# A change to a kernel

A Trainium2 kernel in raw Bass. Each change is traced through the code before it is run; then its result is given, and at the end why.

## The inputs

From the reference program:

~~~python
kernel_name = 'mk_gnn_resnorm_d4_gnn_r32_267b1c'
~~~

The reference program's inputs, by name, type and shape:

~~~text
x: float32 [3125, 128]
src: int32 [53125]
dst: int32 [53125]
edge_type_4: int32 [53125]
edge_weight: float32 [53125]
L0_gnn_Wq: float32 [5, 128, 128]
L0_gnn_bq: float32 [5, 128]
L0_gnn_Wk: float32 [5, 128, 128]
L0_gnn_bk: float32 [5, 128]
L0_gnn_Wv: float32 [5, 128, 128]
L0_gnn_bv: float32 [5, 128]
L0_gnn_Ws: float32 [5, 128, 128]
L0_gnn_bs: float32 [5, 128]
L0_gnn_ln_g: float32 [4, 128]
L0_gnn_ln_b: float32 [4, 128]
L1_gnn_W: float32 [4, 128, 128]
L1_gnn_attn: float32 [4, 4, 64]
L2_gnn_W1: float32 [128, 128]
L2_gnn_b1: float32 [128]
L2_gnn_W2: float32 [128, 128]
L2_gnn_b2: float32 [128]
L3_gnn_weight: float32 [128, 128]
L3_gnn_bias: float32 [128]
~~~

## The kernel

This version passes the check below. Parts that the changes do not touch are left out, as marked.

~~~python
import concourse.bass as bass
from concourse import mybir
from contextlib import ExitStack
NEG = -1.0e30
P = 128
N = 3125
D = 128
H = 4
HD = D // H
R = 4
CONVS = 5
EDGES = 53125
TG = 32
QG = TG // 4
GROUPS = -(-EDGES // (P * TG))
T = GROUPS * TG
BW = 512
NB = -(-(N + P) // BW)
NPAD = NB * BW
ROW = H * (TG + 1)
RW = D + 2 * H
NT = NPAD // P
SCALE = 1.0 / float(HD) ** 0.5
EPS = 1.0e-5
# ... lines 25 to 30 stand in the diff
    q_tab = nc.dram_tensor("q_tab", [NPAD, D], f32).ap()
# ... lines 32 to 37 stand in the diff
    def sem(name):
        if name not in sems:
            sems[name] = nc.alloc_semaphore(name)
        return sems[name]
    def recycle():
# ... lines 43 to 45 left out
            if n not in kept:
                del sems[n]
        with nc.Block():
# ... lines 49 to 54 stand in the diff
            skip_runtime_bounds_check_because="a destination is at most N, the one of the padding")
        return v
    with root:
        def gsb(name, shape, dt=f32):
            return root.enter_context(nc.sbuf_tensor(name, shape, dt))
# ... lines 60 to 65 stand in the diff
        ones = gsb("ones", [P, P])
        mean_w = gsb("mean_w", [P, P])
        head_sel = gsb("head_sel", [P, P])
# ... lines 69 to 74 left out
        with ExitStack() as scope:
            def sb(name, shape, dt=f32):
                return scope.enter_context(nc.sbuf_tensor(name, shape, dt))
# ... lines 78 to 80 left out
            first_f = sb("first_f", [P, T])
# ... lines 82 to 91 left out
            with nc.Block() as block:
# ... lines 93 to 105 left out
                def _(act):
                    act.wait_ge(sem("setup_zero"), 1)
                    for tab in sum_tab:
                        for b in range(NB):
                            act.dma_start(tab[b * BW:(b + 1) * BW, :].rearrange("(j p) f -> p j f", p=P),
                                          zero[:, :].unsqueeze(1).to_broadcast([P, 4, D])).then_inc(sem("zeroed"), 16)
                        act.dma_start(tab[NPAD:NPAD + P, :], zero[:, :]).then_inc(sem("zeroed"), 16)
                @block.gpsimd
                def _(pool):
                    nc.gpsimd.iota(iota_i[:, :], pattern=[[1, P]], base=0, channel_multiplier=0)
                    nc.gpsimd.iota(part_i[:, :], pattern=[[0, P]], base=0,
                                   channel_multiplier=1).then_inc(iota_done, 1)
                @block.vector
                def _(dve):
# ... lines 120 to 139 left out
                    dve.wait_ge(in_sem, 16 * (5 + 3 * H + 4))
                    v.tensor_copy(dst_f[:, :], dst_ci[:, :])
                    v.tensor_copy(seg_f[:, :, :], seg_i[:, :, :])
# ... lines 143 to 148 stand in the diff
                        link(v.tensor_tensor(o, blocks(seg_f[:, 0, :], P), blocks(seg_f[:, k, :], P), ALU.not_equal))
                    for o in (rstF, rstB):
                        link(v.tensor_scalar(o[:, :], o[:, :], NEG, None, ALU.mult))
                    for o, a, b in ((blocks(rowrF[:, :], ROW), 2, 3), (blocks(rowrB[:, :], ROW)[:, :, ::-1], 0, 1)):
                        for h in range(H):
                            at = h * (TG + 1) + (1 if a == 2 else 0)
# ... lines 155 to 160 stand in the diff
                          F=many, B=many, rowF=few, rowB=few, CF=few, CB=few, sumF=few, sumB=few,
                          ini_row=([C, 2, P], f32), ini=([P, 2, C], f32), m=([P, P], f32), d=([P, P], f32),
                          ex=([P, P], f32), keep=([P, 2, P], bf16), row_keep=([C, 2, ROW], bf16),
# ... lines 164 to 168 left out
        PIECES = ["tails", "carries", "maxima", "sum_tails", "sum_carries", "weights", "end"]
        LAG = QG + 4
        def linker(dve, tag, C, G, piece):
# ... lines 172 to 176 left out
            def done():
                after = PIECES[PIECES.index(piece) + 1]
# ... lines 179 to 258 left out
            v.tensor_scalar(b["keep"][:, 0, :], rstF[:, ds(g * P, P)], 0.0, None, ALU.is_equal)
            v.tensor_scalar(b["keep"][:, 1, :], rstB[:, ds(g * P, P)], 0.0, None, ALU.is_equal)
# ... lines 261 to 301 left out
            v.tensor_tensor(b["factor"][:, :], b["total"][:, :], b["ini"][:, 0, :], ALU.mult)
# ... lines 303 to 338 left out
            nc.tensor.matmul(pX[:, 128:128 + C], head_sel[:, :], b["factor"][:, :], start=True, stop=True)
            nc.tensor.transpose(pX[:, 0:128], b["ex"][:, :], ident[:, :]).then_inc(sem(tag + "att_turned"), 1)
        def copy_weights(act, b, tag, par, G, pX):
            act.wait_ge(sem(tag + "att_turned"), G + 1)
            nc.scalar.activation(b["attE"][:, par, :, :], pX[:, 0:128].rearrange("p (h t) -> p h t", h=H),
                                 ACT.Copy).then_inc(sem(tag + "attE"), 1)
# ... lines 345 to 365 left out
        def turns_between(pe, b, tag, q, G, pM, pX):
            if q == 1:
                turn_carries(pe, b, tag, G, pM, 1)
            if q == 2:
                turn_sum_tails(pe, b, tag, G, pM)
            if q == 3:
                turn_weights(pe, b, tag, G, pX)
        def shifted(g, q, par, by):
            step, q = divmod(q + by, QG)
            g = g + step if step else g
            if isinstance(g, int) and not 0 <= g < GROUPS:
                return None
            return g, q, par if step % 2 == 0 else 1 - par
# ... lines 379 to 382 left out
        def halved(g, par):
            return (g - par) // 2
        LAST = GROUPS - 1
        def all_turns(eng, turn, tail=LAG):
            def group(g, par):
                for q in range(QG):
                    turn(g, q, par)
# ... lines 390 to 398 left out
        def gather_group(pool, tag, l, g, par, tab, idx_all, idx_now, rows, read="alpha", used="msg"):
# ... lines 400 to 420 left out
            last.then_inc(sem(tag + "taken"), 1)
            dve.wait_ge(sem(tag + "taken"), l * GROUPS + g + 1)
# ... lines 423 to 432 left out
        def conv_project(l, sb, pb):
            w = sb("w", [P, 4 * D])
            bias = sb("bias", [P, 3 * D])
            stage = sb("stage", [P, 2, 4, 3 * D])
            pp = [pb(f"pp{i}", [P, 512]) for i in range(4)]
            loaded, prod, copied = sem("proj_w"), sem("proj_prod"), sem("proj_copied")
# ... lines 439 to 441 left out
            with nc.Block() as block:
# ... lines 443 to 458 left out
                def _(pe):
                    pe.wait_ge(loaded, 32 * (l + 1))
                    for t in range(nt):
                        if t >= 4:
                            pe.wait_ge(copied, l * nt + t - 3)
                        nc.tensor.matmul(pp[t % 4][:, 0:3 * D], xT[:, t * P:(t + 1) * P], w[:, 0:3 * D],
                                         start=True, stop=True).then_inc(prod, 1)
                @block.vector
                def _(dve):
                    dve.wait_ge(loaded, 32 * (l + 1))
                    for t in range(nt):
# ... lines 470 to 474 left out
                        nc.vector.tensor_tensor(stage[:, b % 2, t % 4, :], pp[t % 4][:, 0:3 * D], bias[:, :],
                                                ALU.add).then_inc(copied, 1)
# ... lines 477 to 508 stand in the diff
                            at = bases(sp, g * TG + 4 * q)
                            if not (skip(g) and q < 4):
                                sp.wait_ge(sem(tag + "qx"), n - 3)
                                settle(sp)
# ... lines 513 to 531 stand in the diff
                        pe.wait_ge(sem(f"{tag}qwin{q % 4}"), 64 * ((l * GROUPS + g) * (QG // 4) + q // 4 + 1))
# ... lines 533 to 643 stand in the diff
                        rows_there(dve, l, halved(g, par), par, q)
                        s = par * TG + 4 * q
                        if not (skip(g) and q == 0):
                            dve.wait_ge(sem(tag + "alpha"), n)
                        v.tensor_tensor(prodb[:, :, :], kv[:, s:s + 4, 0:D], pQ[q % 2][:, :, :],
                                        ALU.mult).then_inc(sem(tag + "prod"), 1)
                    def score(g, q, par):
                        dve.wait_ge(sem(tag + "prod"), quad(g, q) + 1)
# ... lines 652 to 695 stand in the diff
                    v.memset(sm["sumB"][:, :, :], 0.0)
# ... lines 697 to 704 stand in the diff
            ps = [pb(f"ns_p{i}", [P, BW]) for i in range(3)]
            pm = [pb(f"ns_m{i}", [P, BW]) for i in range(4)]
            pv = pb("ns_v", [NB, BW])
# ... lines 708 to 715 left out
            with nc.Block() as block:
                @block.sync
                def _(sp):
# ... lines 719 to 723 left out
                    if kind == "last":
                        sp.wait_ge(S_("skip"), o + NB)
# ... lines 726 to 750 left out
                def _(act):
# ... lines 752 to 760 left out
                    if kind == "conv":
                        for b in range(NB):
                            act.wait_ge(S_("cols"), 16 * (l + 1))
                            act.wait_ge(S_("norm"), o + b + 1)
                            a.activation(s[:, blk(b)], h[:, blk(b)], ACT.Gelu, bias=cols[:, 2:3],
                                         scale=cols[:, 1:2]).then_inc(S_("act"), 1)
                @block.vector
                def _(dve):
# ... lines 769 to 783 left out
                    for b in range(NB):
                        dve.wait_ge(S_("spread"), o + b + 1)
                        to = h if kind == "conv" else xT
# ... lines 787 to 791 left out
        def conv_nodes(l, kind, sb, pb, acc, w):
            tag = "n0_"
            v, a = nc.vector, nc.scalar
            def pre(eng, what, ps, S_, o, blk):
                if what == "tensor":
                    for b in range(NB):
                        if b >= 3:
                            eng.wait_ge(S_("sum"), o + b - 2)
                        nc.tensor.matmul(ps[b % 3][:, :], w[:, 3 * D:4 * D], xT[:, blk(b)], start=True,
                                         stop=True).then_inc(S_("skip"), 1)
                elif kind == "last":
                    for b in range(NB):
                        eng.wait_ge(S_("sum"), o + b + 1)
                        a.activation(acc[:, blk(b)], acc[:, blk(b)], ACT.Gelu).then_inc(S_("gelu"), 1)
            def form(dve, h, s, ps, cols, S_, o, blk):
                out_ = acc if kind == "last" else h
                for b in range(NB):
                    dve.wait_ge(S_("skip"), o + b + 1)
# ... lines 810 to 820 left out
            node_stage(tag, l, kind, sb, pb, dict(
                cols=col0[ds(l, 1), :, :].rearrange("l p n -> (l p) n"), pre=pre, form=form))
        def maker(scope, space, suffix):
# ... lines 824 to 830 stand in the diff
                    w = conv_project(l, lambda name, *a: (wide if name == "w" else narrow)(name, *a),
                                     maker(part, nc.psum_tensor, kind))
                with ExitStack() as part:
# ... lines 834 to 836 left out
        def rel_project(sb, pb):
            wcat = sb("wcat", [P, R, RW])
            wt = sb("wt", [P, R, P])
            at = sb("at", [P, R, 2 * H])
# ... lines 841 to 846 left out
            copied, dsts = sem("rp_copied"), sem("rp_dsts")
            stored = [sem("rp_stored0"), sem("rp_stored1")]
            with nc.Block() as block:
                @block.sync
                def _(sp):
                    sp.dma_start(wcat[:, :, 0:D], w1).then_inc(loaded, 16)
                    sp.dma_start(wt[:, :, :], w1T).then_inc(loaded, 16)
                    sp.dma_start(at[:, :, :], a1.rearrange("o r k h -> o r (k h)")).then_inc(loaded, 16)
                    for b in range(NB):
                        sp.wait_ge(copied, 8 * (b + 1))
                        for r in range(R):
                            first = r * NPAD + b * BW
# ... lines 859 to 893 left out
                def _(dve):
                    for b in range(NB):
                        dve.wait_ge(copied, 8 * (b + 1))
                        if b >= 2:
                            dve.wait_ge(stored[b % 2], 80 * (b // 2))
                        v.tensor_copy(ad[:, b % 2, :, :].rearrange("p j (r h) -> p j r h", h=H),
                                      stage[:, b % 2, :, :, D + H:RW]).then_inc(dsts, 1)
        def rel_edges(sb, pb, acc, deg, type_f, mask, last_mask, cuts, idx1):
            tag = "r_"
            rows = sb("rows", [P, 2 * TG, RW])
            S = sb("S", [P, 2 * TG, P])
            minus_rel = sb("minus_rel", [P, 2, TG])
            away = sb("away", [P, 2, 4, P])
            ST = sb("ST", [P, 2, 4, P])
# ... lines 908 to 910 left out
            wide = sb("wide", [P, 2, 4, D])
            msg = sb("msg", [P, 2, 4, D])
# ... lines 913 to 929 left out
                def _(pool):
                    gather_all(pool, lambda g, par: gather_group(pool, tag, 0, g, par, rel_tab, idx1, idx_now, rows))
# ... lines 932 to 948 left out
                    def scores_turn(g, q, par):
                        n = quad(g, q)
                        pe.wait_ge(sem(tag + "S"), n + 1)
                        if not (skip(g) and q == 0):
                            pe.wait_ge(sem(tag + "ST"), n)
                        for j in range(4):
                            last = nc.tensor.transpose(pT[:, j, :], S[:, par * TG + 4 * q + j, :], ident[:, :])
                        last.then_inc(sem(tag + "turned"), 1)
                    def scores(g, q, par):
                        n = quad(g, q)
                        pe.wait_ge(sem(tag + "ST"), n + 1)
# ... lines 960 to 968 left out
                        pe.wait_ge(sem(tag + "msg"), m + 1)
                        if not (skip(g) and q < 2):
                            pe.wait_ge(sem(tag + "acc"), 4 * (m - 1))
# ... lines 972 to 988 left out
                        last.then_inc(sem(tag + "agg"), 1)
# ... lines 990 to 1010 left out
                            act.wait_ge(sem(tag + "taken"), g + 1)
# ... lines 1012 to 1014 left out
                        last.then_inc(sem(tag + "away"), 1)
                        act.wait_ge(sem(tag + "away"), n + 1)
                        if not (isinstance(g, int) and g < 2):
                            act.wait_ge(sem(tag + "agg"), n - 2 * QG + 1)
                        s = par * TG + 4 * q
                        nc.scalar.activation(S[:, s:s + 4, :], away[:, q % 2, :, :], ACT.Relu, bias=ones[:, 0:1],
                                             scale=-1.0).then_inc(sem(tag + "S"), 1)
                    def st_copy(g, q):
                        n = quad(g, q)
                        act.wait_ge(sem(tag + "turned"), n + 1)
                        if not (skip(g) and q < 2):
                            act.wait_ge(sem(tag + "qx"), n - 1)
                        nc.scalar.activation(ST[:, q % 2, :, :], pT[:, :, :], ACT.Copy
                                             ).then_inc(sem(tag + "ST"), 1)
# ... lines 1029 to 1031 left out
                            act.wait_ge(sem(tag + "attE"), g + 1)
                        if not (skip(g) and q < 2):
                            act.wait_ge(sem(tag + "msg"), m - 1)
# ... lines 1035 to 1037 left out
                                             ).then_inc(sem(tag + "wide"), 1)
# ... lines 1039 to 1065 left out
                        dve.wait_ge(sem(tag + "wide"), m + 1)
                        if not (skip(g) and q < 2):
                            dve.wait_ge(sem(tag + "agg"), m - 1)
                        s = par * TG + 4 * q
                        v.tensor_tensor(msg[:, q % 2, :, :], rows[:, s:s + 4, 0:D], wide[:, q % 2, :, :],
                                        ALU.mult).then_inc(sem(tag + "msg"), 1)
                    def take(g, par):
                        v.tensor_scalar(minus_rel[:, par, :], rel[:, ds(g * TG, TG)], -1.0, None, ALU.mult
                                        ).then_inc(sem(tag + "taken"), 1)
# ... lines 1075 to 1077 left out
                            dve.wait_ge(sem(tag + "agg"), m + 1)
                        if not (skip(g) and q == 0 and j == 0):
                            dve.wait_ge(sem(tag + "acc"), 4 * m + j)
                            dve.wait_ge(sem(tag + "deg"), 4 * m + j)
                        win = acc[:, ds(at[j], P)]
                        v.tensor_tensor(win, win, pA[q % 2][:, j, :], ALU.add).then_inc(sem(tag + "acc"), 1)
# ... lines 1084 to 1114 left out
                        dve.wait_ge(sem(tag + "agg"), g * QG + 7 + k)
# ... lines 1116 to 1130 left out
                        dve.wait_ge(sem(tag + "attE"), G + 1)
                        link(v.tensor_tensor(carried[:, :], carried[:, :], pM[:, 128:128 + R], ALU.mult))
                        link(v.tensor_scalar(carried[:, :], carried[:, :], cuts_now[:, 0, :], None, ALU.mult))
                        dve.wait_ge(sem(tag + "acc"), 4 * QG * G)
# ... lines 1135 to 1180 left out
                    dve.wait_ge(sem(tag + "clear"), 1)
# ... lines 1182 to 1194 left out
                def _(sp):
                    sp.dma_start(tc_i[:, :], type_c).then_inc(sem("rt_in"), 16)
                    sp.dma_start(ends_i[:, 0, :], dst_c).then_inc(sem("rt_in"), 16)
                    for k, row in enumerate((first_row, last_row, last_prev)):
                        sp.dma_start(ends_i[:, 1 + k, :], row.to_broadcast([P, T])).then_inc(sem("rt_in"), 16)
                    for h in range(H):
                        sp.dma_start(tr_i[h * TG:(h + 1) * TG, :], type_r).then_inc(sem("rt_in"), 16)
# ... lines 1202 to 1231 left out
                def _(dve):
                    dve.wait_ge(sem("rn_sd"), 2)
                    v.reciprocal(dinv_n[:, :], dinv_n[:, :])
                    v.reciprocal(dinv_f[:, :], dinv_f[:, :])
# ... lines 1236 to 1289 left out
                def _(sp):
                    for b in range(NB):
                        sp.wait_ge(copied, 4 * (b + 1))
                        sp.dma_start(h_tab[b * BW:(b + 1) * BW, :].rearrange("(j p) f -> p j f", p=P),
                                     stage[:, b % 2, :, :]).then_inc(stored[b % 2], 16)
                    sp.wait_ge(stored[0], 16 * ((NB + 1) // 2))
                    sp.wait_ge(stored[1], 16 * (NB // 2))
                @block.tensor
                def _(pe):
                    for t in range(NT):
                        if t >= 4:
                            pe.wait_ge(copied, t - 3)
                        nc.tensor.matmul(pp[t % 4][:, :], x[:, t * P:(t + 1) * P], w[:, :], start=True,
                                         stop=True).then_inc(prod, 1)
# ... lines 1304 to 1315 left out
            S = sb("S", [P, 2, 4, P])
# ... lines 1317 to 1324 left out
                def _(pool):
                    gather_all(pool, lambda g, par: gather_group(pool, tag, 0, g, par, h_tab, src_all, idx_now, rows,
                                                                 "agg", "agg"))
# ... lines 1328 to 1332 left out
                            pe.wait_ge(sem(tag + "S"), n + 1)
                            rows_there(pe, turn, half, par, q)
                            if not (skip(g) and q < 2):
                                pe.wait_ge(sem(tag + "acc"), 4 * (n - 1))
# ... lines 1337 to 1339 left out
                            last.then_inc(sem(tag + "agg"), 1)
# ... lines 1341 to 1349 left out
                            dve.wait_ge(sem(tag + "agg"), quad(g, q) - 1)
# ... lines 1351 to 1354 left out
                        last.then_inc(sem(tag + "S"), 1)
# ... lines 1356 to 1358 left out
                        dve.wait_ge(sem(tag + "agg"), n + 1)
                        for j in range(4):
                            if not (first and j == 0):
                                dve.wait_ge(sem(tag + "acc"), 4 * n + j)
                            win = acc[:, ds(at[j], P)]
                            v.tensor_tensor(win, win, pA[q % 2][:, j, :], ALU.add).then_inc(sem(tag + "acc"), 1)
                    v.memset(acc[:, :], 0.0).then_inc(sem(tag + "clear"), 1)
                    dve.wait_ge(sem(tag + "clear"), 1)
# ... lines 1367 to 1383 left out
                def _(sp):
                    for to, source in pairs:
                        sp.dma_start(to, source).then_inc(sem(tag), 16)
                    sp.wait_ge(sem(tag), 16 * len(pairs))
# ... lines 1388 to 1429 left out
                                def _(pe):
                                    own(pe, xT, ps, S_, blk)
# ... lines 1432 to 1445 left out
                                def _(act):
                                    for b in range(NB):
                                        act.wait_ge(S_("neg"), b + 1)
                                        a.activation(tmp[0][:, blk(b)], tmp[0][:, blk(b)], ACT.Exp).then_inc(S_("exp"), 1)
# ... lines 1450 to 1464 left out
            before = sb("before", [P, P])
# ... lines 1466 to 1529 left out
                            pe.wait_ge(sem(tag + "built"), n + 1)
# ... lines 1531 to 1561 left out
                    def take(g):
                        take_group(dve, tag, 0, g, [(now["rel"][:, :], rel, 1), (now["ew"][:, :], ew, 1),
                                                    (now["src"][:, :], src_f, 1)])
# ... lines 1565 to 1571 left out
                        v.tensor_scalar(Sw[:, q % 2, j, :], iota_row[:, :], now["rel"][:, t:t + 1],
                                        now["ew"][:, t:t + 1], ALU.is_equal, ALU.mult)
# ... lines 1574 to 1576 left out
                            ins.then_inc(sem(tag + "built"), 1)
# ... lines 1578 to 1583 left out
                            dve.wait_ge(sem(tag + "built"), n + 1)
# ... lines 1585 to 1603 left out
                                                   op1=ALU.mult).then_inc(sem(tag + "first"), 1)
                            if nxt:
                                build(*nxt, 2)
                            dve.wait_ge(sem(tag + "first"), n + 1)
# ... lines 1608 to 1628 left out
        def scatter_layer():
            v = nc.vector
            tag = "w_"
            with ExitStack() as keep:
                wide = maker(keep, nc.sbuf_tensor, "_w")
# ... lines 1634 to 1636 left out
                    def _(sp):
                        sp.dma_start(w[:, :], w3).then_inc(sem("w_in"), 16)
                        sp.dma_start(ew[:, :], ew_c).then_inc(sem("w_in"), 16)
                        sp.wait_ge(sem("w_in"), 32)
                        sp.wait_ge(sem("zeroed"), 16 * 8 * (NB + 1))
# ... lines 1642 to 1645 left out
                with ExitStack() as part:
                    sb = maker(part, nc.sbuf_tensor, tag)
                    parts = sb("parts", [P, 2, 8, 4, D])
                    def fetch(eng, S_, tables):
                        for b in range(NB):
                            if b >= 2:
                                eng.wait_ge(S_("summed"), b - 1)
# ... lines 1653 to 1656 left out
                    def pre(eng, what, ps, S_, o, blk):
                        if what != "tensor":
                            return
                        for b in range(NB):
                            eng.wait_ge(S_(f"parts{b % 2}"), 128 * (b // 2 + 1))
                            if b >= 3:
                                eng.wait_ge(S_("z"), 2 * (b - 3) + 1)
# ... lines 1664 to 1668 left out
                    def form(dve, h, s, ps, cols, S_, o, blk):
                        for b in range(NB):
# ... lines 1671 to 1675 left out
                                                   ).then_inc(S_("z"), 1)
                            dve.wait_ge(S_("z"), 2 * b + 2)
# ... lines 1678 to 1683 stand in the diff
        recycle()
        with ExitStack() as scope:
            dinv_f = scope.enter_context(nc.sbuf_tensor("dinv_f", [P, NPAD], f32))
            dinv_n = scope.enter_context(nc.sbuf_tensor("dinv_n", [P, NT], f32))
# ... lines 1688 to 1692 left out
        with nc.Block() as block:
            @block.sync
            def _(sp):
                sp.dma_start(out, xT[:, 0:N]).then_inc(sem("stored"), 16)
                sp.wait_ge(sem("stored"), 16)
_INS = ["xT_in", "src_c", "src_row", "dst_c", "dst_row", "prev_row", "next_row", "first_row", "first_next", "last_row",
        "last_prev", "type_c", "type_r", "ew_c", "w0", "b0", "col0", "w1", "w1T", "a1", "w2", "b2", "w3", "b3"]
def kernel(**inputs):
# ... lines 1701 to 1706 left out
    src = np.concatenate([z["src"], np.zeros(pad, np.int32)])
# ... lines 1708 to 1711 left out
    nxt = np.concatenate([dst[1:], np.full(1, -1, np.int32)])
# ... lines 1713 to 1745 left out
~~~

## The check

Each version is built for the chip and then run in the instruction-level simulator with its race detector on. The run must end, and the outputs must be finite and agree with the reference within bounds. A version can fail by a data race, a semaphore race, a deadlock, NaN or inf, wrong values, a read of memory that it has not written, or a refusal by the build. The simulator fills memory that was never written with NaN and refuses most reads of bytes that still belong to an earlier tile. The race detector takes semaphore waits and drains, with what follows from them, as order. Queue order serves between TensorE's matmuls and transposes, except in the row-tile case below; on another engine it does not order a compute instruction's write after an earlier compute instruction's read, whatever the distance. It also counts as data races, when nothing orders them, two engines on one PSUM bank and 32-partition quadrant, reads included; two matmuls from different row tiles of one tiling mode into one bank and quadrant; and two Pool instructions in which different Q7 cores both read or both write the same 16 partitions, the cores being counted from each operand's start partition. A wait on an engine's compute instruction covers its earlier compute instructions. Most reads of SBUF or PSUM bytes last written under another tensor's name are refused, padding included.

## Change 1, to the kernel above

~~~diff
--- before.py
+++ after.py
@@ -25,6 +25,7 @@
 def gnn_kernel(nc, xT_in, src_c, src_row, dst_c, dst_row, prev_row, next_row, first_row, first_next, last_row,
                last_prev, type_c, type_r, ew_c, w0, b0, col0, w1, w1T, a1, w2, b2, w3, b3, out):
     f32, i32, bf16 = mybir.dt.float32, mybir.dt.int32, mybir.dt.bfloat16
+    u8, f8 = mybir.dt.uint8, mybir.dt.float8e4
     ALU, ACT, AX = mybir.AluOpType, mybir.ActivationFunctionType, mybir.AxisListType
     ds = bass.ds
     kv_tab = nc.dram_tensor("kv_tab", [NPAD, 2 * D], f32).ap()
@@ -32,6 +33,8 @@
     rel_tab = nc.dram_tensor("rel_tab", [R * NPAD, RW], f32).ap()
     adst_tab = nc.dram_tensor("adst_tab", [NPAD, R * H], f32).ap()
     h_tab = nc.dram_tensor("h_tab", [NPAD, D], f32).ap()
+    st_tab = nc.dram_tensor("st_tab", [GROUPS * P, TG * P], u8).ap()
+    s_tab = nc.dram_tensor("s_tab", [GROUPS * P, TG * P], u8).ap()
     sum_tab = [nc.dram_tensor(f"sum_tab{k}", [NPAD + P, D], f32).ap() for k in range(8)]
     root = ExitStack()
     sems = {}
@@ -49,6 +52,16 @@
             pass
     def settle(eng):
         eng.sem_inc(sem(f"settled_{eng.engine.name}"), 1)
+    def base(eng, first):
+        _, v = nc.values_load_multi_w_load_instructions(
+            base_i[0:1, ds(first, 1)], engines=[eng.engine], min_val=0, max_val=N,
+            skip_runtime_bounds_check_because="a destination is at most N, the one of the padding")
+        return v[0]
+    def offsets(eng, first):
+        _, v = nc.values_load_multi_w_load_instructions(
+            off_i[0:1, ds(first, 4)], engines=[eng.engine], min_val=0, max_val=3 * P,
+            skip_runtime_bounds_check_because="every node has an edge to itself, so 128 edges span at most 128 nodes")
+        return v
     def bases(eng, first):
         _, v = nc.values_load_multi_w_load_instructions(
             base_i[0:1, ds(first, 4)], engines=[eng.engine], min_val=0, max_val=N,
@@ -60,6 +73,7 @@
         xT = gsb("xT", [P, NPAD])
         src_all = gsb("src_all", [P, T], i32)
         base_i = gsb("base_i", [1, T], i32)
+        off_i = gsb("off_i", [1, T], i32)
         rel = gsb("rel", [P, T])
         iota_row = gsb("iota_row", [P, P])
         ident = gsb("ident", [P, P])
@@ -143,6 +157,9 @@
                     v.tensor_copy(edge_f[:, :, :], edge_i[:, :, :])
                     link(v.tensor_copy(first_f[:, :], first_b[:, :]))
                     link(v.tensor_tensor(rel[:, :], dst_f[:, :], first_f[:, :], ALU.subtract))
+                    fours = first_f[0:1, :].rearrange("p (n j) -> p n j", j=4)
+                    v.tensor_tensor(off_i[:, :].rearrange("p (n j) -> p n j", j=4), fours,
+                                    fours[:, :, 0:1].to_broadcast([1, T // 4, 4]), ALU.subtract)
                     def blocks(t, n):
                         return t.rearrange("p (g e) -> p g e", e=n)
                     for o, k in ((blocks(rstF[:, :], P), 1), (blocks(rstB[:, :], P)[:, :, ::-1], 2)):
@@ -155,6 +172,61 @@
                             link(v.tensor_tensor(o[:, :, at:at + TG], blocks(edge_f[:, a, :], TG),
                                                  blocks(edge_f[:, b, :], TG), ALU.not_equal))
                             link(v.tensor_scalar(o[:, :, at:at + TG], o[:, :, at:at + TG], NEG, None, ALU.mult))
+        def one_hot_tables():
+            with ExitStack() as part:
+                sb, pb = maker(part, nc.sbuf_tensor, "_o"), maker(part, nc.psum_tensor, "_o")
+                v = nc.vector
+                ident8 = sb("ident8", [P, P], f8)
+                st8 = sb("st8", [P, 2, TG * P], f8)
+                s8 = sb("s8", [P, 2, TG, P], f8)
+                pT = [pb(f"pT{i}", [P, 4, P]) for i in range(4)]
+                built, turned, copied = sem("o_built"), sem("o_turned"), sem("o_copied")
+                st_out, s_out = [sem("o_st_out0"), sem("o_st_out1")], [sem("o_s_out0"), sem("o_s_out1")]
+                with nc.Block() as block:
+                    @block.vector
+                    def _(dve):
+                        v.tensor_copy(ident8[:, :], ident[:, :], saturate=False)
+                        for g in range(GROUPS):
+                            if g >= 2:
+                                dve.wait_ge(s_out[g % 2], 16 * (g // 2))
+                                dve.wait_ge(turned, QG * (g - 1))
+                            v.tensor_tensor(s8[:, g % 2, :, :], iota_row[:, :].unsqueeze(1).to_broadcast([P, TG, P]),
+                                            rel[:, g * TG:(g + 1) * TG].unsqueeze(2).to_broadcast([P, TG, P]),
+                                            ALU.is_equal, saturate=False).then_inc(built, 1)
+                    @block.tensor
+                    def _(pe):
+                        for n in range(T // 4):
+                            g, q = divmod(n, QG)
+                            pe.wait_ge(built, g + 1)
+                            if n >= 4:
+                                pe.wait_ge(copied, n - 3)
+                            for j in range(4):
+                                last = nc.tensor.matmul(pT[n % 4][:, j, :], s8[:, g % 2, 4 * q + j, :], ident8[:, :],
+                                                        start=True, stop=True)
+                            last.then_inc(turned, 1)
+                    @block.scalar
+                    def _(act):
+                        for n in range(T // 4):
+                            g, q = divmod(n, QG)
+                            if q == 0 and g >= 2:
+                                act.wait_ge(st_out[g % 2], 16 * (g // 2))
+                            act.wait_ge(turned, n + 1)
+                            nc.scalar.activation(st8[:, g % 2, q * 4 * P:(q + 1) * 4 * P],
+                                                 pT[n % 4][:, :, :].rearrange("p j e -> p (j e)"), ACT.Copy,
+                                                 saturate=False).then_inc(copied, 1)
+                    @block.sync
+                    def _(sp):
+                        for g in range(GROUPS):
+                            sp.wait_ge(built, g + 1)
+                            sp.dma_start(s_tab[g * P:(g + 1) * P, :],
+                                         s8[:, g % 2, :, :].rearrange("p t e -> p (t e)").bitcast(u8)
+                                         ).then_inc(s_out[g % 2], 16)
+                            sp.wait_ge(copied, (g + 1) * QG)
+                            sp.dma_start(st_tab[g * P:(g + 1) * P, :], st8[:, g % 2, :].bitcast(u8)
+                                         ).then_inc(st_out[g % 2], 16)
+                        for k in range(2):
+                            sp.wait_ge(st_out[k], 16 * ((GROUPS + 1 - k) // 2))
+                            sp.wait_ge(s_out[k], 16 * ((GROUPS + 1 - k) // 2))
         def softmax_buffers(sb, C):
             few, many = ([C, H, TG + 1], f32), ([P, C, P], f32)
             shapes = dict(L=([P, P], f32), Lc=many if C > 1 else ([P, 1], f32), pen=([P, C, P] if C > 1 else [P, 1], bf16),
@@ -477,32 +549,39 @@
             return w
         def conv_edges(l, sb, pb, acc):
             tag = "c_"
+            SUM = LAG + 1
+            OUT = LAG + 2
             kv = sb("kv", [P, 2 * TG, 2 * D])
-            S = sb("S", [P, 2 * TG, P])
-            ST = sb("ST", [P, 2, 4, P])
+            st8 = sb("st8", [P, 2, TG * P], f8)
+            s8 = sb("s8", [P, 2, TG * P], f8)
+            S = sb("S", [P, 2, 4 * P])
+            ST = sb("ST", [P, 2, 4 * P])
             qwin = sb("qwin", [P, 4, 4, D])
             prodb = sb("prodb", [P, 4, D])
-            wide = sb("wide", [P, 2, 4, D])
             msg = sb("msg", [P, 2, 4, D])
             idx_now = sb("idx_now", [P, 2, TG], i32)
-            minus_rel = sb("minus_rel", [P, 2, TG])
-            away = sb("away", [P, 2, 4, P])
+            factor_now = sb("factor_now", [P, 2, 1])
+            blank = sb("blank", [P, 4 * P], bf16)
             sm = softmax_buffers(sb, 1)
-            pT = [pb(f"pT{i}", [P, 4, P]) for i in range(2)]
             pQ = [pb(f"pQ{i}", [P, 4, D]) for i in range(2)]
-            pA = [pb(f"pA{i}", [P, 4, P]) for i in range(2)]
+            pA = [pb(f"pA{i}", [P, 4 * P]) for i in range(2)]
             pM = pb("pM", [P, 512])
-            pX = pb("pX", [P, 512])
             def quad(g, q):
                 return (l * GROUPS + g) * QG + q
             def skip(g):
                 return isinstance(g, int) and g == 0
+            def nth(g, par):
+                return l * ((GROUPS + 1) // 2 - par) + halved(g, par) + 1
             with nc.Block() as block:
                 @block.gpsimd
                 def _(pool):
                     gather_all(pool, lambda g, par: gather_group(pool, tag, l, g, par, kv_tab, src_all, idx_now, kv))
                 @block.sync
                 def _(sp):
+                    def scatter_rows(g, par):
+                        sp.dma_start(st8[:, par, :].bitcast(u8), st_tab[ds(g * P, P), :]).then_inc(sem(f"{tag}st_in{par}"), 16)
+                    def sum_rows(g, par):
+                        sp.dma_start(s8[:, par, :].bitcast(u8), s_tab[ds(g * P, P), :]).then_inc(sem(f"{tag}s_in{par}"), 16)
                     def group(g, par):
                         for q in range(QG):
                             n = quad(g, q)
@@ -513,19 +592,29 @@
                             for j in range(4):
                                 sp.dma_start(qwin[:, q % 4, j, :], q_tab[ds(at[j], P), :]
                                              ).then_inc(sem(f"{tag}qwin{q % 4}"), 16)
-                    group(0, 0)
-                    with sp.Fori(1, GROUPS) as g:
-                        group(g, None)
+                            if q == 1 and not skip(g):
+                                if not (isinstance(g, int) and g < 3):
+                                    sp.wait_ge(sem(tag + "S"), quad(g - 2, 0))
+                                    settle(sp)
+                                sum_rows(g - 1, 1 - par)
+                            if q == 4 and not (isinstance(g, int) and g == LAST):
+                                if not skip(g):
+                                    sp.wait_ge(sem(tag + "ST"), quad(g, 0))
+                                    settle(sp)
+                                scatter_rows(g + 1, 1 - par)
+                    scatter_rows(0, 0)
+                    for g in range(3):
+                        group(g, g % 2)
+                    with sp.Fori(1, (GROUPS - 1) // 2 - 1) as k:
+                        group(2 * k + 1, 1)
+                        group(2 * k + 2, 0)
+                    group(LAST - 1, 1)
+                    group(LAST, 0)
+                    sp.wait_ge(sem(tag + "S"), quad(LAST - 1, 0))
+                    settle(sp)
+                    sum_rows(LAST, 0)
                 @block.tensor
                 def _(pe):
-                    def scores_turn(g, q, par):
-                        n = quad(g, q)
-                        pe.wait_ge(sem(tag + "S"), n + 1)
-                        if not (skip(g) and q < 2):
-                            pe.wait_ge(sem(tag + "ST"), n - 1)
-                        for j in range(4):
-                            last = nc.tensor.transpose(pT[q % 2][:, j, :], S[:, par * TG + 4 * q + j, :], ident[:, :])
-                        last.then_inc(sem(tag + "turned"), 1)
                     def scores(g, q, par):
                         n = quad(g, q)
                         pe.wait_ge(sem(tag + "ST"), n + 1)
@@ -533,111 +622,114 @@
                         if not (skip(g) and q < 2):
                             pe.wait_ge(sem(tag + "prod"), n - 1)
                         for j in range(4):
-                            last = nc.tensor.matmul(pQ[q % 2][:, j, :], ST[:, q % 2, j, :], qwin[:, q % 4, j, :],
-                                                    start=True, stop=True)
+                            last = nc.tensor.matmul(pQ[q % 2][:, j, :], ST[:, q % 2, j * P:(j + 1) * P],
+                                                    qwin[:, q % 4, j, :], start=True, stop=True)
                         last.then_inc(sem(tag + "qx"), 1)
                     def sums(g, q, par):
                         m = quad(g, q)
+                        at = offsets(pe, g * TG + 4 * q)
+                        pe.wait_ge(sem(tag + "S"), m + 1)
                         pe.wait_ge(sem(tag + "msg"), m + 1)
                         if not (skip(g) and q < 2):
-                            pe.wait_ge(sem(tag + "acc"), 4 * (m - 1))
+                            pe.wait_ge(sem(tag + "out"), m - 1)
+                            pe.wait_ge(sem(tag + "joined"), m - 1)
+                        if skip(g) and q == 0:
+                            pe.wait_ge(sem(tag + "clear"), 2 * (l + 1))
+                        nc.tensor.matmul(pA[q % 2][:, :], blank[:, 0:P], blank[:, :], start=True, stop=False)
                         for j in range(4):
-                            last = nc.tensor.matmul(pA[q % 2][:, j, :], msg[:, q % 2, j, :],
-                                                    S[:, par * TG + 4 * q + j, :], start=True, stop=True)
+                            to = pA[q % 2][:, 0:P] if j == 0 else pA[q % 2][:, ds(at[j], P)]
+                            last = nc.tensor.matmul(to, msg[:, q % 2, j, :], S[:, q % 2, j * P:(j + 1) * P],
+                                                    start=False, stop=j == 3)
                         last.then_inc(sem(tag + "agg"), 1)
                     def turn(g, q, par):
-                        nxt, after, late = (shifted(g, q, par, by) for by in (2, 1, -LAG))
+                        after, late = (shifted(g, q, par, by) for by in (1, -SUM))
                         if started(g):
                             G = l * GROUPS + g - 1
                             turns_first(pe, sm, tag, q, par, G, pM)
                         if after:
                             scores(*after)
-                        if nxt:
-                            scores_turn(*nxt)
                         if started(g):
-                            turns_between(pe, sm, tag, q, G, pM, pX)
+                            turns_between(pe, sm, tag, q, G, pM, pM)
                         if late:
                             sums(*late)
-                    scores_turn(0, 0, 0)
-                    scores_turn(0, 1, 0)
                     scores(0, 0, 0)
-                    all_turns(pe, turn, LAG + 1)
+                    all_turns(pe, turn, OUT)
                 @block.scalar
                 def _(act):
-                    def build(g, q, par):
+                    def scatter_cast(g, q, par):
                         n = quad(g, q)
                         if q == 0:
-                            act.wait_ge(sem(tag + "taken"), l * GROUPS + g + 1)
-                        for j in range(4):
-                            last = nc.scalar.activation(away[:, q % 2, j, :], iota_row[:, :], ACT.Abs,
-                                                        bias=minus_rel[:, par, 4 * q + j:4 * q + j + 1])
-                        last.then_inc(sem(tag + "away"), 1)
-                        act.wait_ge(sem(tag + "away"), n + 1)
-                        if not (isinstance(g, int) and g < 2):
-                            act.wait_ge(sem(tag + "agg"), n - 2 * QG + 1)
-                        s = par * TG + 4 * q
-                        nc.scalar.activation(S[:, s:s + 4, :], away[:, q % 2, :, :], ACT.Relu, bias=ones[:, 0:1],
-                                             scale=-1.0).then_inc(sem(tag + "S"), 1)
-                    def st_copy(g, q):
-                        n = quad(g, q)
-                        act.wait_ge(sem(tag + "turned"), n + 1)
+                            act.wait_ge(sem(f"{tag}st_in{par}"), 16 * nth(g, par))
                         if not (skip(g) and q < 2):
                             act.wait_ge(sem(tag + "qx"), n - 1)
-                        nc.scalar.activation(ST[:, q % 2, :, :], pT[q % 2][:, :, :], ACT.Copy
+                        settle(act)
+                        nc.scalar.activation(ST[:, q % 2, :], st8[:, par, q * 4 * P:(q + 1) * 4 * P], ACT.Copy
                                              ).then_inc(sem(tag + "ST"), 1)
-                    def spread(g, q, par):
+                    def sum_cast(g, q, par):
                         m = quad(g, q)
                         if q == 0:
-                            act.wait_ge(sem(tag + "attE"), l * GROUPS + g + 1)
+                            act.wait_ge(sem(f"{tag}s_in{par}"), 16 * nth(g, par))
                         if not (skip(g) and q < 2):
-                            act.wait_ge(sem(tag + "msg"), m - 1)
-                        src = sm["attE"][:, par, :, 4 * q:4 * q + 4].rearrange("p h t -> p t h")
-                        nc.scalar.activation(wide[:, q % 2, :, :].rearrange("p t (h f) -> p t h f", h=H),
-                                             src.unsqueeze(3).to_broadcast([P, 4, H, HD]), ACT.Copy
-                                             ).then_inc(sem(tag + "wide"), 1)
+                            act.wait_ge(sem(tag + "agg"), m - 1)
+                        settle(act)
+                        nc.scalar.activation(S[:, q % 2, :], s8[:, par, q * 4 * P:(q + 1) * 4 * P], ACT.Copy
+                                             ).then_inc(sem(tag + "S"), 1)
+                    def put_out(g, q, par):
+                        m = quad(g, q)
+                        at = base(act, g * TG + 4 * q)
+                        act.wait_ge(sem(tag + "agg"), m + 1)
+                        if not (skip(g) and q == 0):
+                            act.wait_ge(sem(tag + "out"), m)
+                        nc.scalar.activation(acc[:, 1:][:, ds(at, 4 * P - 1)], pA[q % 2][:, 1:4 * P], ACT.Copy
+                                             ).then_inc(sem(tag + "out"), 1)
                     def turn(g, q, par):
-                        far, nxt, late = (shifted(g, q, par, by) for by in (3, 2, -LAG))
+                        far, late, last = (shifted(g, q, par, by) for by in (2, -LAG, -OUT))
                         G = l * GROUPS + g - 1
                         if started(g) and q == 0:
                             copy_alpha(act, sm, tag, G, pM)
                         if started(g) and q == 2:
                             exps(act, sm, tag, G, SCALE)
                         if late:
-                            spread(*late)
-                        if nxt:
-                            st_copy(*nxt[:2])
+                            sum_cast(*late)
+                        if last:
+                            put_out(*last)
+                        if far:
+                            scatter_cast(*far)
                         if started(g) and q == 3:
-                            copy_weights(act, sm, tag, 1 - par, G, pX)
-                        if far:
-                            build(*far)
-                    build(0, 0, 0)
-                    build(0, 1, 0)
-                    st_copy(0, 0)
-                    st_copy(0, 1)
-                    build(0, 2, 0)
-                    all_turns(act, turn, LAG + 1)
+                            copy_weights(act, sm, tag, 1 - par, G, pM)
+                    scatter_cast(0, 0, 0)
+                    scatter_cast(0, 1, 0)
+                    all_turns(act, turn, OUT)
                 @block.vector
                 def _(dve):
                     v = nc.vector
                     def weigh(g, q, par):
                         m = quad(g, q)
-                        dve.wait_ge(sem(tag + "wide"), m + 1)
+                        if q == 0:
+                            dve.wait_ge(sem(tag + "attE"), l * GROUPS + g + 1)
                         if not (skip(g) and q < 2):
                             dve.wait_ge(sem(tag + "agg"), m - 1)
                         s = par * TG + 4 * q
-                        v.tensor_tensor(msg[:, q % 2, :, :], kv[:, s:s + 4, D:2 * D], wide[:, q % 2, :, :],
-                                        ALU.mult).then_inc(sem(tag + "msg"), 1)
-                    def take(g, par):
-                        v.tensor_scalar(minus_rel[:, par, :], rel[:, ds(g * TG, TG)], -1.0, None, ALU.mult
-                                        ).then_inc(sem(tag + "taken"), 1)
-                    def add(g, q, at, j):
+                        att = sm["attE"][:, par, :, 4 * q:4 * q + 4].rearrange("p h t -> p t h")
+                        heads = lambda x: x.rearrange("p t (h f) -> p t h f", h=H)
+                        v.tensor_tensor(heads(msg[:, q % 2, :, :]), heads(kv[:, s:s + 4, D:2 * D]),
+                                        att.unsqueeze(3).to_broadcast([P, 4, H, HD]), ALU.mult
+                                        ).then_inc(sem(tag + "msg"), 1)
+                    def join(g, q, par):
                         m = quad(g, q)
-                        if j == 0:
-                            dve.wait_ge(sem(tag + "agg"), m + 1)
-                        if not (skip(g) and q == 0 and j == 0):
-                            dve.wait_ge(sem(tag + "acc"), 4 * m + j)
-                        win = acc[:, ds(at[j], P)]
-                        v.tensor_tensor(win, win, pA[q % 2][:, j, :], ALU.add).then_inc(sem(tag + "acc"), 1)
+                        at = base(dve, g * TG + 4 * q)
+                        dve.wait_ge(sem(tag + "agg"), m + 1)
+                        if not (skip(g) and q == 0):
+                            dve.wait_ge(sem(tag + "out"), m)
+                            dve.wait_ge(sem(tag + "joined"), m)
+                        col = acc[:, ds(at, 1)]
+                        if q == 0:
+                            dve.wait_ge(sem(tag + "factor"), l * GROUPS + g + 1)
+                            v.scalar_tensor_tensor(out=col, in0=col, scalar=factor_now[:, par, :],
+                                                   in1=pA[q % 2][:, 0:1], op0=ALU.mult, op1=ALU.add
+                                                   ).then_inc(sem(tag + "joined"), 1)
+                        else:
+                            v.tensor_tensor(col, col, pA[q % 2][:, 0:1], ALU.add).then_inc(sem(tag + "joined"), 1)
                     def products(g, q, par):
                         n = quad(g, q)
                         dve.wait_ge(sem(tag + "qx"), n + 1)
@@ -652,44 +744,28 @@
                         v.tensor_reduce(sm["alpha"][:, par, :, 4 * q:4 * q + 4].rearrange("p h t -> p t h"),
                                         prodb[:, :, :].rearrange("p t (h f) -> p t h f", h=H), AX.X,
                                         ALU.add).then_inc(sem(tag + "alpha"), 1)
-                    def rescale(g):
+                    def take_factor(g, par):
                         G = l * GROUPS + g
-                        _, at = nc.values_load_multi_w_load_instructions(
-                            base_i[0:1, ds(g * TG, 1)], engines=[dve.engine], min_val=0, max_val=N,
-                            skip_runtime_bounds_check_because="a destination")
                         dve.wait_ge(sem(tag + "attE"), G + 1)
-                        if not skip(g):
-                            dve.wait_ge(sem(tag + "acc"), 4 * QG * G)
-                        col = acc[:, ds(at[0], 1)]
-                        v.tensor_scalar(col, col, pX[:, 128:129], None, ALU.mult).then_inc(sem(tag + "scaled"), 1)
-                        dve.wait_ge(sem(tag + "scaled"), G + 1)
-                        settle(dve)
+                        v.tensor_copy(factor_now[:, par, :], pM[:, 128:129]).then_inc(sem(tag + "factor"), 1)
                     def turn(g, q, par):
-                        nxt, late, last = (shifted(g, q, par, by) for by in (4, -LAG, -LAG - 1))
+                        late, last = (shifted(g, q, par, by) for by in (-LAG, -OUT))
                         G = l * GROUPS + g - 1
-                        at = bases(dve, last[0] * TG + 4 * last[1]) if last else None
-                        if last:
-                            add(last[0], last[1], at, 0)
                         if scored(g):
                             products(g, q, par)
                         if started(g):
                             softmax_early(dve, sm, tag, q, g - 1, G, pM)
-                        if last:
-                            add(last[0], last[1], at, 1)
                         if late:
                             weigh(*late)
-                        if last:
-                            add(last[0], last[1], at, 2)
                         if scored(g):
                             score(g, q, par)
-                        if last:
-                            add(last[0], last[1], at, 3)
-                        if nxt and nxt[1] == 0:
-                            take(nxt[0], nxt[2])
                         if started(g):
                             softmax_late(dve, sm, tag, q, g - 1, G, pM, None)
                             if q == 4:
-                                rescale(g - 1)
+                                take_factor(g - 1, 1 - par)
+                        if last:
+                            join(*last)
+                    v.memset(blank[:, :], 0.0)
                     v.memset(acc[:, :], 0.0).then_inc(sem(tag + "clear"), 1)
                     v.memset(sm["rowF"][:, :, :], NEG)
                     v.memset(sm["sumF"][:, :, :], 0.0)
@@ -697,8 +773,7 @@
                     v.memset(sm["rowB"][:, :, :], NEG).then_inc(sem(tag + "clear"), 1)
                     dve.wait_ge(sem(tag + "clear"), 2 * (l + 1))
                     settle(dve)
-                    take(0, 0)
-                    all_turns(dve, turn, LAG + 1)
+                    all_turns(dve, turn, OUT)
         def node_stage(tag, l, kind, sb, pb, extra):
             h = sb("ns_h", [P, NPAD])
             s = sb("ns_s", [P, NPAD])
@@ -824,7 +899,7 @@
             return lambda name, shape, dt=f32: scope.enter_context(space(name + suffix, shape, dt))
         def conv_layer(l, kind):
             with ExitStack() as keep:
-                acc = maker(keep, nc.sbuf_tensor, kind)("acc", [P, NPAD])
+                acc = maker(keep, nc.sbuf_tensor, kind)("acc", [P, NPAD + P])
                 with ExitStack() as part:
                     wide = maker(keep, nc.sbuf_tensor, kind)
                     narrow = maker(part, nc.sbuf_tensor, kind)
@@ -1678,6 +1753,7 @@
                             v.tensor_tensor(t, t, xT[:, blk(b)], ALU.add).then_inc(S_("h"), 1)
                     node_stage("n3_", 0, "weighted", sb, maker(part, nc.psum_tensor, tag),
                                dict(cols=b3, pre=pre, form=form, fetch=fetch))
+        one_hot_tables()
         with nc.Fori(0, CONVS - 1) as l:
             conv_layer(l, "conv")
         conv_layer(CONVS - 1, "last")
~~~

### Trace

1. Hunks in order.
- Adds `u8`, `f8`; DRAM tables `st_tab`, `s_tab` of [13·128, 4096] bytes.
- Adds register loaders `base`, `offsets`, the tensor `off_i` [1, 416] and one VectorE write of it in setup.
- Adds `one_hot_tables`: `ident8`, `s8`, `st8`, four PSUM banks `pT`, semaphores `o_*`.
- `conv_edges`: `S`, `ST` become two-slot casts of `s8`, `st8`; `pT`, `pX`, `wide`, `away` go; `pM` takes the role of `pX`; `blank` and `factor_now` are new.
- SP loads table rows by parity, on `c_st_in*` and `c_s_in*`.
- PE `sums` accumulates four tiles into one bank; ACT `put_out` and DVE `join` replace `add` and `rescale`.
- `acc` widens to NPAD + P; `one_hot_tables()` runs before the layers.
Constants: QG = 8, GROUPS = 13, T = 416, NPAD = 3584, LAG = 12, SUM = 13, OUT = 14, LAST = 12.

2. `off_i`. It reads `first_f`, written by `link(v.tensor_copy(first_f...))`; the linked `rel` line stands between them. The body of `link` is left out. Readers sit in later blocks. Three tiles ahead span at most 384 nodes, so `at[j] + P` ≤ 512 fits the bank.

3. `one_hot_tables`. Is `ident8` ordered before PE? It precedes the first `s8` build on DVE, and `pe.wait_ge(built, 1)` covers earlier DVE instructions. For g = 2, DVE waits `s_out[0]` ≥ 16 and `turned` ≥ 8, the DMA and PE readers of group 0. At g = 12 the waits are 96 and 88, groups 10 and before. PE at n = 4 waits `copied` ≥ 1 for bank 0. ACT at g = 2, q = 0 waits `st_out[0]` ≥ 16. The final waits are 112 and 96, seven and six DMAs.

4. SP table loads. `scatter_rows(g+1)` at q = 4 overwrites the slot of group g−1 after `ST` ≥ quad(g, 0), the count of all casts through group g−1. `sum_rows(g−1)` overwrites the slot of group g−3 after `S` ≥ quad(g−2, 0). The loop `Fori(1, 5)` covers groups 3 to 10 with the right parities. The tail `sum_rows(12, 0)` waits quad(11, 0), covering group 10. `nth` gives 7 per layer for parity 0 and 6 for parity 1, which matches the loads. A second increment on one parity semaphore comes only after the casts that followed the earlier wait, so each wait is met by one DMA.

5. Deadlock among these? With turn t = 8g + q: SP group g, q = 1 needs `qx` ≥ n−3, made by PE at t = 8g−4, and sum casts made at t ≤ 8g−5. ACT first needs that load at t = 8g+4. The scatter load for g+1 is issued at SP quad 8g+4 and needed by ACT at t = 8g+6. For `pA`: `sums(m)` at t = m+13 waits `out` and `joined` ≥ m−1, both issued at t = m+12 from `agg` of t = m+11. Every wait points to an earlier turn, so no cycle appears.

6. Accumulation in `pA`. The `blank` matmul with `start=True` writes zeros over all 512 columns and sets the bits; the four following matmuls add. The Trainium skill, "PSUM — Partial Sum Buffer", states that a matmul without the first flag adds where the bit is set. `blank` is memset before the first `clear` increment, and PE waits `clear` ≥ 2(l+1).

7. Readers of `pA[q % 2]`. After `sums(m)` increments `agg` to m+1, two engines read this bank:
- ACT `put_out(m)`: waits `agg` ≥ m+1 and `out` ≥ m, then reads `pA[q % 2][:, 1:4 * P]`.
- DVE `join(m)`: waits `agg` ≥ m+1, `out` ≥ m, `joined` ≥ m, then reads `pA[q % 2][:, 0:1]`.
Does anything order these two? `put_out(m)` raises `out` to m+1, while `join(m)` waits only for m, which is `put_out(m−1)` on the other bank. `put_out` never waits on `joined`. `pA` is [128, 512] fp32, one 2 KiB bank, and both reads cover all four quadrants.

8. Indirect order, layer 0, m = 0. Both run at t = 14 (g = 1, q = 6); `skip(0) and q == 0` drops the `out` waits.
- ACT before `put_out(0)` waits in `sum_cast(2)` on `agg` ≥ 1, that is `sums(0)` at PE t = 13. That instruction cannot follow `join(0)`, since `join(0)` waits on it. ACT's softmax steps stand at q = 0, 2, 3.
- DVE before `join(0)` runs `products(14)`, waiting for `scores(14)` at PE t = 13, which needed the `ST` cast from ACT t = 12. `weigh(2)` waits `agg` ≥ 1. The `factor` wait is DVE's own.
- The softmax pieces are left out. The printed ACT increments they could wait on come from q ≤ 3 or from later turns.
Neither read follows the other. The same PSUM page states that a ScalarE read and a VectorE read on one bank and quadrant collide even on disjoint columns, and the check counts this as a data race. It repeats for every m.

9. `acc` between the two. `put_out(m)` writes columns at+1 to at+511 and `join(m)` touches column at only. `put_out(m+1)` writes above at(m+1) ≥ at(m), clear of `join(m)`. `join(m+1)` waits `out` ≥ m+1 before reading what `put_out(m)` wrote. The largest column is 3125 + 511 = 3636 < 3712.

10. `pM` in place of `pX`. `turn_weights` at q = 3 writes `pM[:, 0:129]`, where earlier only `pX` was touched. `copy_weights` reads it after `att_turned`, and `take_factor` after `attE` ≥ G+1, so ACT and DVE are ordered there. Whether the q = 3 write follows the readers of `turn_sum_tails` is decided in lines left out. A conflict here would come at t = 11 and would also be a data race.

11. Removed waits. `taken`, `away`, `turned` and `wide` go with their buffers, `acc` and `scaled` with `add` and `rescale`. The `kv` reuse uses `alpha` and `msg`, both still incremented once per quad. `weigh` waits `attE` at q = 0 itself. `factor_now[par]` is rewritten two groups later on DVE, after `joined` waits by later joins cover its reader.

12. Legality and space. SBUF falls: the old `S` took 32 KiB, and the new `st8`, `s8`, `S` take 8 + 8 + 4 KiB. PSUM in `conv_edges` drops from eight banks to five. Each DVE instruction has at most one PSUM input; the DMAs are u8 to u8 without a cast. On `saturate=False`, on an fp32-to-int32 write of `off_i` and on a register-offset matmul output the Trainium skill does not say; a refusal there stays possible but is not shown.

13. Weighing. No deadlock, semaphore fault or out-of-bounds access follows from the printed lines. The bank conflict of steps 7 and 8, ACT and DVE reading `pA[0]` with no wait between them, holds on every schedule from the first quad of layer 0. The `pM` question is only possible and of the same class. The run is expected to stop on a data race, with a build refusal as the smaller alternative.

Verdict before the run: it fails with a data race (chance of passing: 7 in 100).

### Result

The version failed with a data race.

~~~text
PsumBankConflict: PSUM bank conflict (core 0): DVE READ(pA0conv) and the earlier Activation READ(pA0conv) both use PSUM bank 2, partitions 0-31, and nothing orders them: the earlier instruction is Activation instruction #192 and engine DVE is only synchronized with Activation instructions through #188.
Prior Instruction I-7012 : ACT Activation out=[dt.float32@accconv_set:R[Activation_tmp_7010][[3712, 128], [1, 511]]] in=[dt.float32@pA0conv_set+1:[[512, 128], [1, 511]], 0, 1, 0] func=ActivationFunctionType.Copy  update:S[c_out]++1
Current Instruction I-8653 : DVE TensorScalarPtr out=[dt.float32@accconv_set:R[DVE_tmp_8651][[3712, 128], [1, 1]]] in=[dt.float32@accconv_set:R[DVE_tmp_8651][[3712, 128], [1, 1]], dt.float32@factor_nowconv_set:[[2, 128], [1, 1]], dt.float32@pA0conv_set:[[512, 128], [1, 1]]] op0=AluOpType.mult reverse0=False op1=AluOpType.add reverse1=False apply_transpose=False is_tensor_scalar_addr=False is_scalar_tensor_tensor=True is_tensor_tensor_scan=False negate_second_output=False  update:S[c_joined]++1
~~~

## Trying a fix

Steps 7 and 8 found this fault. I-7012 is `put_out`, Activation #192, reading `pA0conv` from column 1; I-8653 is the `q == 0` branch of `join`, reading column 0 of the same bank 2. DVE had waited only through Activation #188. `join` must wait for its own quad's `out`.

~~~diff
--- before.py
+++ after.py
@@ -720,6 +720,6 @@
                         at = base(dve, g * TG + 4 * q)
                         dve.wait_ge(sem(tag + "agg"), m + 1)
+                        dve.wait_ge(sem(tag + "out"), m + 1)
                         if not (skip(g) and q == 0):
-                            dve.wait_ge(sem(tag + "out"), m)
                             dve.wait_ge(sem(tag + "joined"), m)
                         col = acc[:, ds(at, 1)]
~~~

The wait for `m + 1` puts each `join` after `put_out` of the same quad, the first quad included. `sums` already waits for both readers before reusing a bank, so the next reads are ordered too. `put_out` stands earlier in its turn than `join`, and its printed waits point to earlier work. The left-out softmax waits could still close a cycle, and `pM` in place of `pX` could hide a second race; a pass is nevertheless more likely. Chance of passing: 80 in 100.

The patched version passed the check.

The pass confirms that the added wait ends the reported race and closes no cycle; the patched version was not run on a chip. The patch cures the fault. It fixes the order of the two reads of one quad, whose overlap the bank does not allow, and keeps the split between ScalarE and VectorE. "`join` must wait" is too strong: a wait in `put_out` on the quad's `joined` would order the pair as well, untested.

## Why change 1 failed

The deciding rule is in the Trainium skill, "PSUM — Partial Sum Buffer": two engines on one bank and quadrant collide, reads on disjoint columns included. The earlier `conv_edges` could not have this race, because VectorE's `add` alone read `pA`.

A chip would be harmed too whenever the reads overlap in time: that page reports status 1004 and wrong data for colliding readers (not run here).

The trace in hindsight. Step 7 decided it, by comparing the `out` wait of m in `join` with the m + 1 that `put_out(m)` produces; step 8 excluded indirect order.

Steps 2, 8 and 10 rested on left-out lines. "It repeats for every m" is not shown by the run, whose message names one pair.

The build accepted `saturate=False`, the `off_i` write and the register-offset matmul output, which settles step 12. The patched version keeps both `turn_weights` on `pM` and the `take_factor` call, so step 10's doubt is not a fault for the simulator's check.

To carry over. When a change splits the evacuation of one PSUM tile between ScalarE and VectorE, check that waits, direct or through other engines, order the two reads, since disjoint columns of one bank and quadrant still collide. Compare the value waited for with the value that the other engine's read of that tile produces.
